# A change to a kernel

A Trainium2 kernel in raw Bass. Each change is traced through the code before it is run; then its result is given, and at the end why.

## The inputs

From the reference program:

~~~python
kernel_name = 'mk_recurrent_d2_jaxref_r8_dc5f8d'
~~~

The reference program's inputs, by name, type and shape:

~~~text
L0_attn_x: float32 [2, 1024, 128]
L0_attn_WQ: float32 [128, 128]
L0_attn_WK: float32 [128, 128]
L0_attn_WV: float32 [128, 128]
L0_attn_WO: float32 [128, 128]
L0_ffn_gate: float32 [128, 8]
L0_ffn_experts_w1: float32 [8, 128, 512]
L0_ffn_experts_w2: float32 [8, 512, 128]
L0_ffn_experts_w3: float32 [8, 128, 512]
L1_attn_W_omega: float32 [128, 128]
L1_attn_b_omega: float32 [128]
L1_attn_log_scale: float32 [128]
L1_attn_ln_gamma: float32 [512]
L1_attn_ln_beta: float32 [512]
L1_attn_W1: float32 [256, 512]
L1_attn_b1: float32 [256]
L1_attn_W2: float32 [128, 256]
L1_attn_b2: float32 [128]
L1_ffn_router_w: float32 [128, 8]
L1_ffn_w0_kernel: float32 [8, 128, 688]
L1_ffn_w1_kernel: float32 [8, 128, 688]
L1_ffn_wo_kernel: float32 [8, 688, 128]
~~~

## The kernel

This version passes the check below. Parts that the changes do not touch are left out, as marked.

~~~python
from contextlib import ExitStack
import numpy as np
import concourse.bass as bass
from concourse import mybir
ALU = mybir.AluOpType
ACT = mybir.ActivationFunctionType
F32 = mybir.dt.float32
BF16 = mybir.dt.bfloat16
I32 = mybir.dt.int32
I16 = mybir.dt.int16
AX_X = mybir.AxisListType.X
P = 128
B, S, D = 2, 1024, 128
T = B * S
NT = T // P
H, DK = 16, 8
HG = 4
NG = B * (H // HG)
QT = S // P
E = 8
# ... lines 21 to 24 left out
KR = 9 * DK
# ... lines 26 to 34 left out
SCALE = float(DK) ** -0.5
# ... lines 36 to 38 left out
TWO_PI = 2.0 * float(np.pi)
CW1 = 6.28125
CW2 = float(np.float32(TWO_PI - CW1))
CW3 = float(np.float32(TWO_PI - CW1 - CW2))
ROUND = 12582912.0
PI_DOWN = 3.1415925
HALF_PI = float(np.float32(np.pi / 2))
# ... lines 46 to 53 left out
def exp_steps(stage):
    half, kt = STAGES[stage]
    heads = [heads_of(j, 512 - max(0, P * kt - 512 * half)) for j in range(HG)]
    return [("exp", stage, h) for h in heads if h]
def max_steps(g, i):
    steps = []
    for j in range(HG):
        for half in range(2 if i >= QT // 2 else 1):
            heads = heads_of(j, min(512, (i + 1) * P - 512 * half))
            if heads:
                steps.append(("p1", g, heads, i, half))
    return steps
# ... lines 66 to 68 left out
TALL = 96
# ... lines 70 to 74 left out
OPENING, LEAD, ROW_DELAY = 22, 40, 3
def maxima_stream():
    steps, due = [], []
    def count(step):
        steps.append(step)
        for d in due:
            d[0] -= 1
        while due and due[0][0] <= 0:
            steps.append(due.pop(0)[1])
    for g in range(NG):
        for half in range(2):
            for i in MAX_TILES[half]:
                for step in max_steps(g, i):
# ... lines 88 to 94 stand in the diff
        return []
    if turn < CHOICE_STEPS:
        return [("choice",)]
    if turn == CHOICE_STEPS + 1:
        return [("counts",)]
    return [("position",)] if CHOICE_STEPS + 2 <= turn < CHOICE_STEPS + 2 + POSITION_STEPS else []
def all_plans():
    stream = maxima_stream()
# ... lines 103 to 115 stand in the diff
        plan = []
        pair = 0
        for r in range(NS):
            exps = exp_steps(r) if k < NG else []
            for i, step in enumerate(exps):
                plan.append(step)
# ... lines 122 to 127 stand in the diff
            if not exps:
                plan += value_steps(k, r)
            if r == 2 and k > 0:
                plan.append(("turn", k - 1, 1))
            if r == 6 and k < NG:
                plan.append(("turn", k, 0))
        plans[k] = plan
    return plans
# ... lines 136 to 142 left out
def build(nc, x, WQ, WK, WV, WO, gate, w1, w2, w3, WomT, b_om, log_scale, gamma, beta, W1T, b1, W2T, b2,
          router, w0k, w1k, wok, consts, pos_rows, ids, pad_rows, spread_rows, out):
# ... lines 145 to 152 left out
    with ExitStack() as ctx:
# ... lines 154 to 167 left out
        xnT = shared[:, :]
# ... lines 169 to 171 left out
        rstd = sb("rstd", [P, 4, NT])
        rt = sb("rt", [P, 11, NT, E])
        rs = sb("rs", [P, 8, NT])
# ... lines 175 to 179 left out
        gate_sb = sb("gate_sb", [P, 2, 32])
        AW, MW = 101 * 256, 66 * 256
        arena = sb("arena", [P, AW + MW])
        def region(at, words, dt=F32):
            a = arena[:, at:at + words]
            return a if dt is F32 else a.bitcast(dt)
        QK = region(0, 12288, BF16).rearrange("p (s j o t) -> p s j o t", s=3, j=HG, o=2)
# ... lines 187 to 191 left out
        spread_w = region(23808, HG * KR, BF16).rearrange("p (w j r) -> p w j r", w=2, j=HG)
        V = region(20480, NT * H * 9).rearrange("p (n h d) -> p n h d", n=NT, h=H)
        OT = region(22784, 1024)
        mrow = region(23808, 1024, BF16).rearrange("p (s t) -> p s t", s=2)
# ... lines 196 to 200 left out
        mpart = sb("mpart", [P, 32, 2])
# ... lines 202 to 241 left out
        tmpB = region(A2 + 10240, 2048)
        cosT = region(A2 + 12288, 2048)
        sinT = region(A2 + 14336, 2048)
        h1g = region(A2 + 8192, 4096).rearrange("p (o t) -> p o t", o=2)
        banks = ctx.enter_context(nc.psum_tensor("banks", [P, 8, 512], F32))
        psE = banks[:, 0:4, :].rearrange("p (s a) c -> p s (a c)", s=2)
        psM = banks[:, 4:6, :]
        psO = banks[:, 6:8, :].rearrange("p a c -> p (a c)")
# ... lines 250 to 256 stand in the diff
            sg_done hid_done w1_now w3_now y_ps y_done f_done gated ew_free om_ps om_done
            phi_ready abs_ready trig_done ctx_ready sq_done st_ps wprep cb_ps rb_diag rb_ps
            rb_sb h1_ps h1_pre h1_act h2_ps s1_done out_done dve_chain route_op gates_exp gates_d v_ones
            r_done p2_done mem_set zero_o x2_done wg_ps wg_done el_done sqrt_in sqrt_out
            y1_done disp_ps disp_sb oh_ready dest_in sin_done u1_ps g1_ps hid1_done act1_done gate_zero lt_ps lt_sb"""
        Z = {n: sem(n) for n in names.split()}
        mrow_in = [sem(f"mrow_in{i}") for i in range(2)]
        ld_x = [sem(f"ld_x{i}") for i in range(2)]
# ... lines 265 to 285 left out
        @block.sync
        def _(sp):
            for b in range(B):
                sp.dma_start(x_in[:, QT * b:QT * b + QT, :], x_t[:, QT * b:QT * b + QT, :]).then_inc(ld_x[b], 16)
            sp.dma_start(C[:, :], consts).then_inc(Z["ld_const"], 16)
            sp.dma_start(idt[:, :], ids[:, 0:2 * NT]).then_inc(Z["ld_const"], 16)
            sp.dma_start(wqkv[:, 0, :], WQ).then_inc(Z["ld_proj"], 16)
            sp.dma_start(wqkv[:, 1, :], WK).then_inc(Z["ld_proj"], 16)
# ... lines 294 to 299 stand in the diff
            def store_parts(b):
                cols = slice(b * S, (b + 1) * S)
                sp.wait_ge(Z["rem_done"], 4 * (b + 1))
                sp.dma_start(qscr[:, :, cols], parts_q[:, :, cols]).then_inc(qk_store[b], 16)
                for a in range(3):
                    sp.dma_start(kscr[:, a, :, cols], parts_k[:, :, cols]).then_inc(qk_store[b], 16)
            def load_group(g):
                b, hq = divmod(g, H // HG)
                slot = g % 3
# ... lines 309 to 312 left out
                sp.dma_start(QK[0:KR, slot, :, 1, :],
                             bass.AP(kscr.tensor, HG * hq * KR * T + b * S,
                                     [[T, KR], [KR * T, HG], [1, S]])).then_inc(slot_in[slot], 16)
                for j in range(HG):
                    sp.dma_start(QK[0:KR, slot, j, 0, :],
                                 bass.AP(qscr.tensor, (HG * hq + j) * DK * 3 * T + b * S,
                                         [[T, 3 * DK], [0, 3], [1, S]])).then_inc(slot_in[slot], 16)
            def load_block(c, j):
                sp.dma_start(xb0[:, c, :], xs0[bass.ds(j * P, P), :]).then_inc(xb_in[c], 16)
# ... lines 322 to 336 stand in the diff
                    load_group(g + 2)
                if g == 0:
                    sp.dma_start(xs0, pad_rows).then_inc(Z["pads_in"], 16)
                elif g == 1:
                    sp.dma_start(w1_sb.rearrange("p (e i) -> p e i", e=E), w1.rearrange("e h i -> h e i")).then_inc(Z["ld_moe0"], 16)
                elif g == 2:
                    sp.dma_start(w3_sb.rearrange("p (e i) -> p e i", e=E), w3.rearrange("e h i -> h e i")).then_inc(Z["ld_moe0"], 16)
                elif g == 3:
                    sp.dma_start(w2_sb.rearrange("p (e k h) -> p e k h", e=E, k=4),
                                 w2.rearrange("e (k p) h -> p e k h", p=P)).then_inc(Z["ld_moe0"], 16)
                elif g == 4:
                    sp.dma_start(dest1[0:SLOTS1, :].rearrange("(p j) o -> p (j o)", p=P), ids[:, 2 * NT:4 * NT]).then_inc(Z["pads1_in"], 16)
                elif g == 5:
                    sp.dma_start(ys[1][0:2 * T, :], pad_rows[0:2 * T, 0:D]).then_inc(Z["pads1_in"], 16)
# ... lines 351 to 355 left out
            sp.dma_start(x1, x_t).then_inc(Z["ld_posr"], 16)
            sp.dma_start(pscale, bass.AP(pos_rows.tensor, 0, [[0, P], [1, S]])).then_inc(Z["ld_L1"], 16)
            sp.dma_start(rpos, bass.AP(pos_rows.tensor, S, [[0, P], [1, S]])).then_inc(Z["ld_L1"], 16)
            sp.dma_start(iota, bass.AP(pos_rows.tensor, 2 * S, [[0, P], [1, 512]])).then_inc(Z["ld_L1"], 16)
            sp.dma_start(WomT_sb, WomT).then_inc(Z["ld_L1"], 16)
            sp.dma_start(W1g, W1T.rearrange("(c p) o -> p c o", p=P)).then_inc(Z["ld_L1"], 16)
            sp.dma_start(W2T_sb, W2T.rearrange("(c p) o -> p c o", p=P)).then_inc(Z["ld_L1"], 16)
            sp.dma_start(b2_sb, bass.AP(b2.tensor, 0, [[0, P], [1, D]])).then_inc(Z["ld_L1"], 16)
            sp.dma_start(vecs[:, 0:1], b_om.rearrange("(p o) -> p o", o=1)).then_inc(Z["ld_L1"], 16)
            sp.dma_start(vecs[:, 1:2], log_scale.rearrange("(p o) -> p o", o=1)).then_inc(Z["ld_L1"], 16)
            sp.dma_start(vecs[:, 2:6], gamma.rearrange("(c p) -> p c", p=P), allow_slow_non_contiguous=True).then_inc(Z["ld_L1"], 16)
            sp.dma_start(vecs[:, 6:10], beta.rearrange("(c p) -> p c", p=P), allow_slow_non_contiguous=True).then_inc(Z["ld_L1"], 16)
            sp.dma_start(vecs[:, 10:12], b1.rearrange("(c p) -> p c", p=P), allow_slow_non_contiguous=True).then_inc(Z["ld_L1"], 16)
# ... lines 369 to 374 left out
            for c in range(2):
                tiles = slice(8 * c, 8 * c + 8)
                sp.dma_start(ya[:, tiles, :], ys[0][c * S:(c + 1) * S, :].rearrange("(n p) d -> p n d", p=P)).then_inc(ld_y[c], 16)
                sp.dma_start(yb[:, tiles, :], ys[0][T + c * S:T + (c + 1) * S, :].rearrange("(n p) d -> p n d", p=P)).then_inc(ld_y[c], 16)
# ... lines 379 to 397 left out
            for c in range(2):
                tiles = slice(8 * c, 8 * c + 8)
                sp.dma_start(ya[:, tiles, :], ys[1][c * S:(c + 1) * S, :].rearrange("(n p) d -> p n d", p=P)).then_inc(ld_y1[c], 16)
                sp.dma_start(yb[:, tiles, :], ys[1][T + c * S:T + (c + 1) * S, :].rearrange("(n p) d -> p n d", p=P)).then_inc(ld_y1[c], 16)
# ... lines 402 to 406 left out
        def _(pool):
            pool.memset(V, 1.0).then_inc(Z["v_ones"], 1)
            pool.memset(mpart[:, :, :], -BIG).then_inc(Z["mem_set"], 1)
            pool.memset(MP, 0.0).then_inc(Z["mem_set"], 1)
            def scatter_rows():
                for a in range(2):
                    for n in range(NT):
                        pool.wait_ge(Z["e_ready"], SCATTER_AT + 4 * (NT * a + n))
                        pool.indirect_dma_start(xs0, bass.IndirectOffsetOnAxis(ap=posn[:, a, n:n + 1], axis=0),
                                                rows[a][:, n, :], None).then_inc(Z["scattered"], 16)
            def scatter_destinations():
                for a in range(2):
                    pool.wait_ge(Z["routed"], 2 + a)
                    for n in range(NT):
                        if NT * a + n >= 4:
# ... lines 422 to 435 stand in the diff
            scatter_rows()
            def scatter_results(c, j):
                pool.wait_ge(Z["y_done"], j + 1)
                pool.nop(nofuse=True)
                pool.indirect_dma_start(ys[0], bass.IndirectOffsetOnAxis(ap=yb0[:, c, ID_META:ROW].bitcast(I32), axis=0),
                                        yb0[:, c, 0:D], None).then_inc(yb_out[c], 16)
            with pool.Fori(0, NB0 // YB0) as i:
                for c in range(YB0):
                    scatter_results(c, YB0 * i + c)
            pool.wait_ge(Z["pads1_in"], 32)
            scatter_destinations()
            pool.wait_ge(Z["dest_in"], 16)
            for e in range(E):
                pool.wait_ge(Z["y1_done"], e + 1)
                for m in range(4):
                    pool.indirect_dma_start(
                        ys[1], bass.IndirectOffsetOnAxis(ap=dest[:, 4 * e + m:4 * e + m + 1], axis=0),
                        yb1[:, e % 4, m, :], None).then_inc(y1_out[e % 4], 16)
        @block.scalar
        def _(act):
            def sqrt_of(times):
                act.wait_ge(Z["sqrt_in"], times)
                act.activation(rstd[:, 1, :], rstd[:, 0, :], ACT.Sqrt).then_inc(Z["sqrt_out"], 1)
            for b in range(B):
                act.wait_ge(Z["sqrt0_in"], b + 1)
                act.activation(rstd[:, 1, QT * b:QT * b + QT], rstd[:, 0, QT * b:QT * b + QT], ACT.Sqrt).then_inc(Z["sqrt0_out"], 1)
            act.wait_ge(Z["v_ones"], 1)
            def spread_out(copy, u):
                w, half, j = u // 2 % 2, u % 2, u // 4
                act.wait_ge(Z["sel_ps"], u + 1)
                return copy(QK[0:KR, 0, j, w, 512 * half:512 * half + 512], banks[0:KR, SPREAD_BANK[u % 4], :])
            def across_copy(c):
                act.wait_ge(Z["xT_ps"], c + 1)
                act.copy(xnT[:, 512 * c:512 * c + 512], psM[:, 0, :]).then_inc(Z["xT_sb"], 1)
            across_copy(0)
            for c in range(4):
                cols = slice(512 * c, 512 * c + 512)
                for v in (2 * c, 2 * c + 1):
                    part = (parts_q, parts_k)[v % 2]
                    act.wait_ge(Z["proj_ps"], v + 1)
                    act.copy(part[:, 0, cols], psE[:, v % 2, 0:512]).then_inc(Z["p1_done"], 1)
                if c < 3:
                    across_copy(c + 1)
                for v in (2 * c, 2 * c + 1):
                    part = (parts_q, parts_k)[v % 2]
                    act.wait_ge(Z["r_done"], v + 1)
                    act.copy(part[:, 1, cols], rem[:, v % 2, :]).then_inc(Z["p2_done"], 1)
                act.wait_ge(Z["v_ps"], c + 1)
                act.copy(V[:, 4 * c:4 * c + 4, :, 0:DK],
                         psM[:, 1, :].rearrange("p (n h d) -> p n h d", n=4, h=H)).then_inc(Z["v_sb"], 1)
            for u in range(0, 4 * HG, 2):
# ... lines 487 to 492 stand in the diff
            for k in range(NG + 1):
                for step in PLANS[k]:
                    if step[0] == "exp":
                        _, stage, heads = step
                        half, kt = STAGES[stage]
                        r, n = NS * k + stage, 512 - max(0, P * kt - 512 * half)
                        act.wait_ge(Z["e_ready"], e + 1)
                        if r >= 4:
                            act.wait_ge(Z["pv_done"], r - 3)
                        act.activation(Pr[:, r % 4, heads[0]:heads[-1] + 1, 0:n],
                                       ring_e[e % 3][:, 0:len(heads) * n].rearrange("p (j c) -> p j c", j=len(heads)), ACT.Exp,
                                       scale=SCALE).then_inc(Z["e_free"], 1)
                        e += 1
                    elif step[0] == "counts":
                        act.wait_ge(Z["gates_d"], 1)
                        act.activation(rs[:, 3, :], rs[:, 2, :], ACT.Exp).then_inc(Z["gates_exp"], 1)
                    elif step[0] == "evac":
# ... lines 510 to 513 left out
                        act.copy(OT[:, 512 * half:512 * half + 512], O).then_inc(Z["o_evac"], 1)
# ... lines 515 to 525 left out
            def gather_w3(c, j):
                if not isinstance(j, int) or j >= 2:
                    act.wait_ge(Z["u_ps"], j - 1)
                act.reg_load(w3_of[c % 2], blk_e[0:1, bass.ds(j, 1)])
                e = act.snap(w3_of[c % 2], min_val=0, max_val=E - 1)
                act.copy(w_now[:, c % 2, 1, :], w3_sb[:, bass.ds(e * 512, 512)]).then_inc(Z["w3_now"], 1)
            act.wait_ge(Z["ld_moe0"], 48)
# ... lines 533 to 559 left out
            act.wait_ge(Z["ld_L1"], 16 * 12)
            act.activation(vecs[:, 12:13], vecs[:, 1:2], ACT.Exp).then_inc(Z["el_done"], 1)
            sqrt_of(1)
            for c in range(4):
                act.wait_ge(Z["xT_ps"], 5 + c)
                act.copy(xnT[:, 512 * c:512 * c + 512], psM[:, c % 2, :]).then_inc(Z["xT_sb"], 1)
# ... lines 566 to 568 left out
            act.activation(rt[:, 1, :, :], rt[:, 1, :, :], ACT.Exp).then_inc(Z["gates_exp"], 1)
# ... lines 570 to 578 left out
            for e in range(E):
                for k in range(HT):
# ... lines 581 to 596 left out
                    elif (e, k) == (7, 1):
                        act.wait_ge(Z["sum_ps"], 1)
                        act.copy(sums[:, 0, :], psO[:, 0:512]).then_inc(Z["sum_sb"], 1)
            act.wait_ge(Z["sum_ps"], 2)
            act.copy(sums[:, 1, :], psO[:, 512:1024]).then_inc(Z["sum_sb"], 1)
# ... lines 602 to 614 left out
        def _(dve):
            link = chain(dve, "dve_chain")
            def layer_norm(src, times):
# ... lines 618 to 624 left out
                for n in range(NT):
                    ins = dve.tensor_scalar(xn[:, n, :], src[:, n, :], mv[:, n, 0:1], rstd[:, 2, n:n + 1],
                                            ALU.subtract, ALU.mult)
                ins.then_inc(Z["xn_ready"], 1)
            def root(var, times):
                dve.tensor_scalar(rstd[:, 0, :], var, EPS, None, ALU.add).then_inc(Z["sqrt_in"], 1)
                dve.wait_ge(Z["sqrt_out"], times)
                refine(slice(0, NT))
            def refine(tiles):
                var, sq, inv, t = (rstd[:, i, tiles] for i in range(4))
# ... lines 635 to 643 left out
                link(dve.tensor_reduce(t2, t1, AX_X, ALU.max))
                link(dve.tensor_tensor(onehot, t1, over_experts(t2), ALU.is_equal))
            def picked(dst, onehot, values, t):
                link(dve.tensor_tensor(t, onehot, values, ALU.mult))
                link(dve.tensor_reduce(dst, t, AX_X, ALU.add))
            R = [rt[:, i, :, :] for i in range(11)]
            r_ = [rs[:, i, :] for i in range(8)]
            tileS = [C[:, C_DUMP:C_DUMP + NT], C[:, C_DUMP + NT:C_DUMP + 2 * NT]]
# ... lines 652 to 657 stand in the diff
                for n in range(QT * b, QT * b + QT):
                    ins = dve.bn_stats(stat[:, n, :], x_in[:, n, :])
                link(ins)
                for n in range(QT * b, QT * b + QT):
                    ins = dve.bn_aggr(mv[:, n, :], stat[:, n, :])
                link(ins)
                dve.tensor_scalar(rstd[:, 0, tiles], mv[:, tiles, 1], EPS, None, ALU.add).then_inc(Z["sqrt0_in"], 1)
            def normalised(b):
                tiles = slice(QT * b, QT * b + QT)
                dve.wait_ge(Z["sqrt0_out"], b + 1)
                refine(tiles)
                for n in range(QT * b, QT * b + QT):
                    ins = dve.tensor_scalar(xn[:, n, :], x_in[:, n, :], mv[:, n, 0:1], rstd[:, 2, n:n + 1],
# ... lines 671 to 674 left out
            normalised(0).then_inc(Z["half_ready"], 1)
            normalised(1).then_inc(Z["xn_ready"], 1)
            dve.wait_ge(Z["ld_const"], 32)
# ... lines 678 to 682 left out
            dve.memset(ones_b, 1.0).then_inc(Z["bc_done"], 1)
            dve.wait_ge(Z["bc_done"], 1)
            for c in range(4):
                cols = slice(512 * c, 512 * c + 512)
                for v in (2 * c, 2 * c + 1):
                    part = (parts_q, parts_k)[v % 2]
# ... lines 689 to 692 left out
                    dve.tensor_tensor(rem[:, v % 2, :], psE[:, v % 2, 0:512], part[:, 0, cols],
                                      ALU.subtract).then_inc(Z["r_done"], 1)
                for v in (2 * c, 2 * c + 1):
                    part = (parts_q, parts_k)[v % 2]
                    dve.wait_ge(Z["p2_done"], v + 1)
                    dve.wait_ge(Z["r_done"], v + 1)
                    dve.tensor_tensor(part[:, 2, cols], rem[:, v % 2, :], part[:, 1, cols],
                                      ALU.subtract).then_inc(Z["rem_done"], 1)
                if c == 1:
                    dve.wait_ge(Z["rem_done"], 4)
                    for w, part in enumerate((parts_q, parts_k)):
                        for a in range(3):
                            ins = dve.tensor_copy(stacked[32 * a:32 * a + 32, w, :], part[0:32, a, 0:S])
                    ins.then_inc(Z["stacked_done"], 1)
            for u in range(1, 4 * HG, 2):
                w, half, j = u // 2 % 2, u % 2, u // 4
                dve.wait_ge(Z["sel_ps"], u + 1)
                dve.tensor_copy(QK[0:KR, 0, j, w, 512 * half:512 * half + 512], banks[0:KR, SPREAD_BANK[u % 4], :]).then_inc(Z["sel_d"], 1)
# ... lines 711 to 786 left out
            unit = 0
            dve.wait_ge(Z["mem_set"], 2)
            def unit_ready():
                dve.wait_ge(Z["m_ready"], unit + 1)
                return ring_m[unit % 4]
            for k in range(-1, NG + 1):
                for step in PLANS[k]:
                    if step[0] == "p1":
                        _, g, heads, i, half = step
                        n = min(512, (i + 1) * P - 512 * half)
                        ps = unit_ready()
                        part = mpart[:, :, :].rearrange("p (j i) h -> p j i h", j=HG)[:, heads[0]:heads[-1] + 1, i, half]
                        if len(heads) > 1:
                            ins = dve.tensor_reduce(part, ps[:, 0:len(heads) * n].rearrange("p (j c) -> p j c", j=len(heads)), AX_X, ALU.max)
                        elif i // 4 == half:
                            ins = dve.tensor_tensor_reduce(masked[:, unit % 4, 0:n], ps[:, 0:n], tail_mask[:, 512 - n:512], 1.0, -BIG,
                                                           ALU.add, ALU.max, part)
                        else:
                            ins = dve.tensor_reduce(part, ps[:, 0:n], AX_X, ALU.max)
# ... lines 806 to 815 stand in the diff
                        next(positions)
                    elif step[0] == "counts":
                        ps = unit_ready()
                        dve.tensor_copy(R[5], ps[:, 0:128].rearrange("p (n e) -> p n e", e=E))
                        dve.tensor_copy(R[6], ps[:, 256:384].rearrange("p (n e) -> p n e", e=E)).then_inc(Z["pre_sb"], 1)
                        dve.wait_ge(Z["pre_sb"], 1)
                        dve.sem_inc(Z["m_free"], 1)
                        unit += 1
                    elif step[0] == "negmax":
                        _, g, half = step
                        tiles = slice(4 * half, 4 * half + 4)
                        mp = MP[:, g % 2, :, :].rearrange("p (j i) c -> p j i c", j=HG)[:, :, tiles, :]
                        top, low = (msm[:, i, :].rearrange("p (j i) -> p j i", j=HG)[:, :, tiles] for i in range(2))
                        dve.wait_ge(Z["m_free"], unit)
                        link(dve.tensor_reduce(top, mpart[:, :, :].rearrange("p (j i) h -> p j i h", j=HG)[:, :, tiles, :], AX_X, ALU.max))
# ... lines 831 to 834 left out
                    elif step[0] == "maxrow":
                        _, g, half = step
                        ps = unit_ready()
                        if g >= 2:
                            dve.wait_ge(mrow_in[half], 64 * (g - 1))
                        dve.tensor_copy(mrow[:, g % 2, 512 * half:512 * half + 512], ps).then_inc(Z["mrow_ready"], 1)
                        dve.wait_ge(Z["mrow_ready"], 2 * g + half + 1)
                        dve.sem_inc(Z["m_free"], 1)
                        unit += 1
                    elif step[0] == "turn":
                        _, g, half = step
                        b, hq = divmod(g, H // HG)
                        ps = unit_ready().rearrange("p (n j c) -> p n j c", n=4, j=HG)
                        dve.wait_ge(Z["m_free"], unit)
                        link(dve.reciprocal(rc[:, :, :], ps[:, :, :, DK]))
                        n0 = QT * b + 4 * half
                        dve.tensor_tensor(attn[:, n0:n0 + 4, 32 * hq:32 * hq + 32].rearrange("p n (j d) -> p n j d", j=HG),
                                          ps[:, :, :, 0:DK], rc[:, :, :].unsqueeze(3).to_broadcast([P, 4, HG, DK]),
                                          ALU.mult).then_inc(Z["m_free"], 1)
                        unit += 1
# ... lines 855 to 870 left out
            def gather_w1(c, j):
                if not isinstance(j, int) or j >= 2:
                    dve.wait_ge(Z["u_ps"], j - 1)
                dve.reg_load(w1_of[c % 2], blk_e[0:1, bass.ds(j, 1)])
                e = dve.snap(w1_of[c % 2], min_val=0, max_val=E - 1)
                dve.tensor_copy(w_now[:, c % 2, 0, :], w1_sb[:, bass.ds(e * 512, 512)]).then_inc(Z["w1_now"], 1)
            dve.wait_ge(Z["ld_moe0"], 48)
# ... lines 878 to 897 left out
            def combine(sem_, value, c):
                tiles = slice(8 * c, 8 * c + 8)
                dve.wait_ge(sem_, value)
                dve.tensor_tensor(ya[:, tiles, :], ya[:, tiles, :], yb[:, tiles, :], ALU.add).then_inc(Z["f_done"], 1)
            def finish(layer, c):
                tiles = slice(4 * c, 4 * c + 4)
# ... lines 904 to 909 left out
            dve.wait_ge(Z["ld_posr"], 16)
            for c in range(4):
                link(finish(0, c))
            dve.wait_ge(Z["scattered"], 32 * NT)
            dve.wait_ge(Z["rows_ready"], 1)
            layer_norm(x1, 1)
            dve.wait_ge(Z["el_done"], 1)
            dve.memset(vecs[:, 13:14], HALF_PI)
            link(dve.tensor_scalar(pscale, pscale, vecs[:, 12:13], None, ALU.mult))
            dve.wait_ge(Z["cb_ps"], 1)
            link(dve.tensor_tensor(vecs[:, 14:16], psO[:, 0:2], vecs[:, 10:12], ALU.add))
# ... lines 921 to 930 stand in the diff
            link(dve.tensor_reduce(r_[0], R[1], AX_X, ALU.add))
            link(dve.reciprocal(r_[1], r_[0]))
            link(dve.tensor_tensor(R[0], R[1], over_experts(r_[1]), ALU.mult))
            first_max(R[0], r_[0], R[2], R[4], r_[4])
            link(dve.tensor_tensor(R[4], R[2], R[0], ALU.mult))
            link(dve.tensor_tensor(R[1], R[0], R[4], ALU.subtract))
            first_max(R[1], r_[1], R[3], R[4], r_[4])
            dve.tensor_copy(sel_b[:, 0, :, :], R[2])
# ... lines 939 to 947 left out
            def pair(a):
                return a.rearrange("p (g i) e -> p g i e", i=2)
            for a in range(2):
                link(dve.tensor_tensor(pair(pre[a])[:, :, 1, :], pair(pre[a])[:, :, 1, :], pair(tot[a])[:, :, 0, :], ALU.add))
            link(dve.tensor_tensor(pair(R[9])[:, :, 0, :], pair(tot[0])[:, :, 0, :], pair(tot[0])[:, :, 1, :], ALU.add))
            link(dve.tensor_scalar(pair(R[9])[:, :, 0, :], pair(R[9])[:, :, 0, :], float(C1), None, ALU.min))
            slots = C[:, C_SLOT:C_SLOT + NT * E].rearrange("p (n e) -> p n e", e=E)
            for a in range(2):
                if a == 1:
                    for i in range(2):
                        link(dve.tensor_tensor(pair(pre[1])[:, :, i, :], pair(pre[1])[:, :, i, :], pair(R[9])[:, :, 0, :], ALU.add))
# ... lines 959 to 986 left out
            def summed_half(c, t, b):
                cols = slice(S * b, S * b + S)
                link(dve.tensor_tensor_scan(t[:, cols], ones_f[:, 0:1].to_broadcast([P, S]), ctxT[:, c, cols], 0.0, ALU.mult, ALU.add))
            def averaged(t):
                tv = t.rearrange("p (b t) -> p b t", b=B)
                link(dve.tensor_tensor(tv, tv, rpos.unsqueeze(1).to_broadcast([P, B, S]), ALU.mult))
            def phase_half(b):
                cols = slice(S * b, S * b + S)
                dve.wait_ge(Z["om_done"], 4)
                link(dve.tensor_tensor_scan(tmpB[:, cols], ones_f[:, 0:1].to_broadcast([P, S]), tmpA[:, cols], 0.0, ALU.mult, ALU.add))
# ... lines 997 to 1003 left out
            def recurrence(e, k):
# ... lines 1005 to 1019 left out
                elif (e, k) == (2, 3):
                    dve.wait_ge(Z["sin_done"], 1)
                    link(dve.tensor_tensor(ctxT[:, 1, :], xnT, sinT, ALU.mult))
# ... lines 1023 to 1028 left out
                elif (e, k) == (3, 3):
                    dve.wait_ge(Z["trig_done"], 1)
                    link(dve.tensor_tensor(ctxT[:, 0, :], xnT, cosT, ALU.mult))
# ... lines 1032 to 1049 left out
            def context_norm():
# ... lines 1051 to 1058 left out
                for n in range(NT):
                    ins = dve.tensor_scalar(sinT[:, P * n:P * n + P], ident, rstd[:, 2, n:n + 1], None, ALU.mult)
# ... lines 1061 to 1081 left out
            def scaled(u):
                c, o = divmod(u, 2)
                cols = slice(512 * c, 512 * c + 512)
# ... lines 1085 to 1087 left out
            def attended(c):
                dve.wait_ge(Z["h2_ps"], c + 1)
                tiles = slice(4 * c, 4 * c + 4)
# ... lines 1091 to 1093 left out
            def weighted(c):
                tiles = slice(8 * c, 8 * c + 8)
# ... lines 1096 to 1114 left out
        def _(pe):
            def across(n, dst):
                return pe.transpose(dst, xn[:, n, :], ident)
            pe.wait_ge(Z["ld_const"], 32)
            pe.wait_ge(Z["ld_proj"], 64)
            pe.wait_ge(Z["half_ready"], 1)
            def across_chunk(c):
                if c == 2:
                    pe.wait_ge(Z["xn_ready"], 1)
                for n in range(4):
                    ins = across(4 * c + n, psM[:, 0, P * n:P * n + P])
                ins.then_inc(Z["xT_ps"], 1)
            across_chunk(0)
            for c in range(4):
                cols = slice(512 * c, 512 * c + 512)
                pe.wait_ge(Z["xT_sb"], c + 1)
                for v in (2 * c, 2 * c + 1):
                    if v >= 2:
                        pe.wait_ge(Z["r_done"], v - 1)
                    pe.matmul(psE[:, v % 2, 0:512], wqkv[:, v % 2, :], xnT[:, cols], start=True, stop=True).then_inc(Z["proj_ps"], 1)
                if c < 3:
                    across_chunk(c + 1)
                if c:
                    pe.wait_ge(Z["v_sb"], c)
                for n in range(4):
# ... lines 1140 to 1149 stand in the diff
                pe.matmul(ps[:, 0:n], before_b, chosen, start=True, stop=True)
                pe.matmul(ps[:, 256:256 + n], ones_b, chosen, start=True, stop=True).then_inc(Z["pre_ps"], 1)
            pe.wait_ge(Z["ld_spread"], 16)
            pe.wait_ge(Z["stacked_done"], 1)
            for u in range(4 * HG):
                w, half, j = u // 2 % 2, u % 2, u // 4
                if 2 <= u < 4:
                    pe.wait_ge(Z["r_done"], 5 + u)
                elif u >= 4:
                    pe.wait_ge(Z["sel_d" if u % 2 else "sel_a"], u // 2 - 1)
                pe.matmul(banks[0:KR, SPREAD_BANK[u % 4], :], spread_w[0:3 * HG * DK, w, j, :],
                          stacked[0:3 * HG * DK, w, 512 * half:512 * half + 512], start=True, stop=True).then_inc(Z["sel_ps"], 1)
            pe.wait_ge(Z["v_sb"], 4)
            pe.wait_ge(Z["rem_done"], 8)
            pe.wait_ge(Z["bc_done"], 1)
            pe.wait_ge(Z["mem_set"], 2)
            pe.wait_ge(Z["sel_a"], 2 * HG)
            pe.wait_ge(Z["sel_d"], 2 * HG)
            unit = 0
            e = 0
            loaded = -1
            def unit_free():
# ... lines 1172 to 1183 stand in the diff
                        half, kt = STAGES[stage]
                        q, slot = max(P * kt, 512 * half), k % 3
                        n = 512 * half + 512 - q
                        if kt == 0 and heads[0] == 0:
                            pe.wait_ge(mrow_in[half], 64 * (k + 1))
                        if e >= 3:
                            pe.wait_ge(Z["e_free"], e - 2)
                        for at, j in enumerate(heads):
                            ins = pe.matmul(ring_e[e % 3][:, at * n:at * n + n], QK[:, slot, j, 1, P * kt:P * kt + P],
                                            QK[:, slot, j, 0, q:q + n], start=True, stop=kt // 4 != half)
                            if kt // 4 == half:
                                ins = pe.matmul(ring_e[e % 3][:, at * n:at * n + P], upper_b, ident_b, start=False, stop=True)
                        ins.then_inc(Z["e_ready"], 1)
                        e += 1
                    elif step[0] == "p1":
                        _, g, heads, i, half = step
                        slot = g % 3
                        if g > loaded:
                            if g > 0:
                                pe.wait_ge(slot_in[slot], 16 * (HG + 1) * (g // 3 + (slot > 0)))
                            loaded = g
# ... lines 1205 to 1219 stand in the diff
                        pe.wait_ge(Z["pre_ps"], 1)
                        pe.sem_inc(Z["m_ready"], 1)
                        unit += 1
                    elif step[0] == "maxrow":
                        _, g, half = step
                        pe.wait_ge(Z["mp_ready"], 2 * g + half + 1)
                        ps = unit_free()
                        for i in range(4):
                            for j in range(HG):
                                ins = pe.matmul(ps[32 * j:32 * j + 32, P * i:P * i + P],
                                                MP[:, g % 2, j * QT + 4 * half + i, :], ident_b, start=True, stop=True)
                        ins.then_inc(Z["m_ready"], 1)
                        unit += 1
                    elif step[0] == "pv":
# ... lines 1234 to 1240 left out
                        elif kt == 0:
                            pe.wait_ge(Z["zero_o"], 1)
                        for j in range(HG):
                            ins = pe.matmul(O[32 * j:32 * j + DK + 1, q:512], V[:, QT * b + kt, HG * hq + j, :],
                                            Pr[:, r % 4, j, 0:512 - q], start=(kt == 0), stop=(kt == 4 * half + 3))
                        ins.then_inc(Z["pv_done"], 1)
                    elif step[0] == "turn":
                        _, g, half = step
                        pe.wait_ge(Z["o_evac"], 2 * g + half + 1)
                        ps = unit_free()
                        for n in range(4):
                            q = P * (4 * half + n)
                            ins = pe.transpose(ps[:, P * n:P * n + P], OT[:, q:q + P], ident)
                        ins.then_inc(Z["turned"], 1)
                        pe.wait_ge(Z["turned"], 2 * g + half + 1)
                        pe.sem_inc(Z["m_ready"], 1)
                        unit += 1
            pe.wait_ge(Z["m_free"], unit)
# ... lines 1259 to 1264 left out
            def read_expert(c, j):
                pe.reg_load(expert[c % 4], blk_e[0:1, bass.ds(j, 1)])
# ... lines 1267 to 1278 left out
            def down(c, j):
# ... lines 1280 to 1283 left out
                for k in range(4):
                    ins = pe.matmul(psO[:, 512:512 + D], hT0[:, c % 2, P * k:P * k + P],
                                    w2_sb[:, bass.ds(e * 512 + k * P, P)], start=(k == 0), stop=(k == 3))
                ins.then_inc(Z["y_ps"], 1)
            pe.wait_ge(Z["ld_moe0"], 48)
# ... lines 1289 to 1321 left out
            pe.wait_ge(Z["ld_L1"], 16 * 12)
# ... lines 1323 to 1328 left out
            pe.wait_ge(Z["xn_ready"], 2)
            for c in range(4):
                if c >= 2:
                    pe.wait_ge(Z["xT_sb"], 4 + c - 1)
                for n in range(4):
                    ins = across(4 * c + n, psM[:, c % 2, P * n:P * n + P])
                ins.then_inc(Z["xT_ps"], 1)
            for c in range(4):
                pe.wait_ge(Z["xT_sb"], 5 + c)
                ins = pe.matmul(psE[32 * c:32 * c + 32, 0, 0:512], gate_sb[:, 1, :], xnT[:, 512 * c:512 * c + 512],
# ... lines 1339 to 1343 left out
            ins.then_inc(Z["lg_ps"], 1)
            counts(1, 256, psM[:, 1, :])
            pe.wait_ge(Z["ld_L1"], 16 * 12)
            for c in range(4):
                pe.matmul(psE[:, c // 2, 512 * (c % 2):512 * (c % 2) + 512], WomT_sb, xnT[:, 512 * c:512 * c + 512],
# ... lines 1349 to 1385 left out
            def moments(a, src):
# ... lines 1387 to 1391 left out
                ins.then_inc(Z["sum_ps"], 1)
# ... lines 1393 to 1402 left out
            for a in range(2):
                pe.wait_ge(Z["sum_sb"], a + 1)
# ... lines 1405 to 1445 left out
def shape_constants():
    p = np.arange(P)
    n = np.arange(NT)
    c = np.zeros((P, C_W), np.float32)
    c[:, C_ID:C_ID + P] = np.eye(P)
    c[:, C_UP:C_UP + P] = np.where(p[None, :] > p[:, None], -BIG, 0.0)
    c[:, C_LT:C_LT + P] = p[:, None] < p[None, :]
    c[:, C_SEL:C_SEL + E] = E - np.arange(E)
    c[:, C_K128:C_K128 + 16] = P * np.arange(16)
    c[:, C_BLK:C_BLK + NB0] = np.arange(NB0)
    slot = np.arange(E)[None, :] * C1 + 1 + 0 * n[:, None]
    c[:, C_SLOT:C_SLOT + NT * E] = slot.reshape(-1)[None, :]
# ... lines 1458 to 1460 left out
    c[:, C_GRP:C_GRP + NT] = (g % 2) * 2048 + g // 2 - 1.0 / 16.0
    t = np.arange(1, S + 1, dtype=np.float64)
    pos = np.stack([1.0 / np.sqrt(t), 1.0 / t, t]).astype(np.float32)
    ids = np.concatenate([n[None, :] * P + p[:, None], T + n[None, :] * P + p[:, None],
                          2 * T + p[:, None] * 2 * NT + np.arange(2 * NT)[None, :]], 1).astype(np.int32)
    spread = np.zeros((3, HG, DK, 2, HG, DK, 3, 3), np.int16)
    for j in range(HG):
        for d in range(DK):
# ... lines 1469 to 1475 stand in the diff
def kernel(**inputs):
    import numpy as _np
    import concourse.bacc as _bacc
    from concourse import mybir as _mybir
    from concourse.bass_utils import run_bass_kernel_spmd as _run
    nc = _bacc.Bacc("TRN2", target_bir_lowering=False, num_devices=1)
    arrays, args = {}, {}
# ... lines 1483 to 1491 left out
    out = nc.dram_tensor("out_0_dram", (B, S, D), _mybir.dt.float32, kind="ExternalOutput").ap()
    a = [args[n] for n in _INS]
    order = [a[0], a[1], a[2], a[3], a[4], a[5], a[6], a[7], a[8]] + a[9:]
    build(nc, *order, args["consts"], args["pos_rows"], args["ids"], args["pad_rows"], args["spread_rows"], out)
    r = _run(nc, [arrays], core_ids=[0])
    return r.results[0]["out_0_dram"]
~~~

## The check

Each version is built for the chip and then run in the instruction-level simulator with its race detector on. The run must end, and the outputs must be finite and agree with the reference within bounds. A version can fail by a data race, a semaphore race, a deadlock, NaN or inf, wrong values, a read of memory that it has not written, or a refusal by the build. The simulator fills memory that was never written with NaN and refuses most reads of bytes that still belong to an earlier tile.

## Change 1, to the kernel above

~~~diff
--- before.py
+++ after.py
@@ -88,7 +88,9 @@
                     count(step)
             steps.append(("negmax", g, half))
             due.append([ROW_DELAY, ("maxrow", g, half)])
-    return steps + [d[1] for d in due]
+    for d in due:
+        steps += [("pad",)] * d[0] + [d[1]]
+    return steps
 def routing_step(k, pair):
     turn = 12 * (k - 1) + pair // 3
     if k < 1 or pair % 3 != 1 or pair // 3 >= 12:
@@ -103,13 +105,14 @@
     place = [0, 0]
     def maxima(upto):
         part = []
-        while place[0] < len(stream) and (place[1] < upto or stream[place[0]][0] != "p1"):
+        while place[0] < len(stream) and (place[1] < upto or stream[place[0]][0] not in ("p1", "pad")):
             step = stream[place[0]]
             place[0] += 1
-            place[1] += step[0] == "p1"
-            part.append(step)
+            place[1] += step[0] in ("p1", "pad")
+            if step[0] != "pad":
+                part.append(step)
         return part
-    plans = {-1: maxima(14) + [("logits",)] + maxima(OPENING)}
+    plans = {-1: maxima(OPENING)}
     half0 = exp_units(QT // 2)
     n = 0
     for k in range(NG + 1):
@@ -122,6 +125,8 @@
                 n += 1
                 plan += maxima(OPENING + (LEAD + half0 - OPENING) * n // half0 if n < half0 else n + LEAD)
                 plan += routing_step(k, pair)
+                if k == 0 and pair % 4 == 3 and pair < 16:
+                    plan.append(("logits", pair // 4))
                 pair += 1
                 if i == (len(exps) - 1) // 2:
                     plan += value_steps(k, r)
@@ -250,7 +255,7 @@
         ring_e = [banks[:, i, :] for i in range(3)]
         ring_m = [banks[:, 3 + i, :] for i in range(4)]
         O = banks[:, 7, :]
-        names = """sum_ps sum_sb ld_const bc_done zeros_in tall_set half_ready sqrt0_in sqrt0_out ld_spread stacked_done sel_ps sel_a sel_d ld_proj ld_moe0 ld_posr ld_L1 pads_in pads1_in xn_ready xT_ps xT_sb proj_ps
+        names = """sum_ps sum_sb ld_const bc_done rows_in half_ready sqrt0_in sqrt0_out ld_spread stacked_done sel_ps sel_a sel_d ld_proj ld_moe0 ld_posr ld_L1 pads_in pads1_in xn_ready xT_ps xT_sb proj_ps
             p1_done rem_done v_ps v_sb ld_gate lg_ps lg_sb selb_ready pre_ps pre_sb routed
             m_ready m_free e_ready e_free pv_done o_evac turned mp_ready mrow_ready
             aT_ps aT_sb s_ps s_done rows_ready scattered blkpos_ready a_ps a_sb g_ps u_ps
@@ -294,6 +299,12 @@
             sp.dma_start(wqkv[:, 2, :], WV).then_inc(Z["ld_proj"], 16)
             sp.dma_start(wo_sb, WO).then_inc(Z["ld_proj"], 16)
             sp.dma_start(region(23808, HG * KR, I16)[0:3 * HG * DK, :], spread_rows[0:3 * HG * DK, :]).then_inc(Z["ld_spread"], 16)
+            fill = region(0, 12288, I16).rearrange("p (s j o t) -> p s j o t", s=3, j=HG, o=2)
+            for s in range(3):
+                for rows_at, o, value in ((slice(KR, P), 0, 0), (slice(KR, TALL), 1, 0), (slice(TALL, P), 1, 2)):
+                    sp.dma_start(fill[rows_at, s, :, o, :],
+                                 bass.AP(spread_rows.tensor, (3 * HG * DK + value) * 2 * HG * KR,
+                                         [[0, rows_at.stop - rows_at.start], [0, HG], [1, S]])).then_inc(Z["rows_in"], 16)
             sp.wait_ge(Z["gate_zero"], 1)
             sp.dma_start(gate_sb[:, 0, 0:E], gate).then_inc(Z["ld_gate"], 16)
             sp.dma_start(gate_sb[:, 1, 0:E], router).then_inc(Z["ld_gate"], 16)
@@ -322,15 +333,12 @@
             store_parts(0)
             load_group(1)
             store_parts(1)
-            zero_rows = region(0, 12288, I16).rearrange("p (s m t) -> p s m t", s=3, t=S)
-            for s in range(3):
-                sp.dma_start(zero_rows[KR:TALL, s, :, :],
-                             bass.AP(spread_rows.tensor, 3 * HG * DK * 2 * HG * KR, [[0, TALL - KR], [0, 2 * HG], [1, S]])).then_inc(Z["zeros_in"], 16)
             for g in range(NG):
-                sp.wait_ge(Z["tall_set"], 2 * min(g + 1, 3))
+                if g == 0:
+                    sp.wait_ge(Z["rows_in"], 16 * 9)
                 for half in range(2):
                     sp.wait_ge(Z["mrow_ready"], 2 * g + half + 1)
-                    for j in range(HG):
+                    for j in range(HG if g + half else 2):
                         sp.dma_start(QK[TALL:TALL + 3, g % 3, j, 0, 512 * half:512 * half + 512],
                                      mrow[32 * j:32 * j + 3, g % 2, 512 * half:512 * half + 512]).then_inc(mrow_in[half], 16)
                 if 2 <= g + 2 < NG:
@@ -422,14 +430,6 @@
                             pool.wait_ge(Z["hid1_done"], (2 * (NT * a + n) - 4) // 3)
                         pool.indirect_dma_start(dest1, bass.IndirectOffsetOnAxis(ap=posn[:, a, n:n + 1], axis=0),
                                                 idt[:, NT * a + n:NT * a + n + 1], None).then_inc(Z["scattered"], 16)
-            pool.wait_ge(Z["mem_set"], 2)
-            pool.wait_ge(Z["sel_ps"], 4 * HG)
-            for s in range(3):
-                if s:
-                    pool.wait_ge(Z["tall_set"], 2 * s)
-                pool.memset(QK[TALL:P, s, :, 1, :], 1.0).then_inc(Z["tall_set"], 1)
-                pool.wait_ge(Z["tall_set"], 2 * s + 1)
-                pool.memset(QK[TALL:P, s, :, 0, :], 0.0).then_inc(Z["tall_set"], 1)
             pool.wait_ge(Z["pads_in"], 16)
             pool.wait_ge(Z["routed"], 1)
             pool.wait_ge(Z["rows_ready"], 1)
@@ -487,6 +487,12 @@
                 spread_out(act.copy, u).then_inc(Z["sel_a"], 1)
             act.wait_ge(Z["xn_ready"], 1)
             act.copy(rows[1][:, :, 0:D], xn).then_inc(Z["rows_ready"], 1)
+            act.wait_ge(Z["mem_set"], 1)
+            act.activation(rs[:, 3, 0:2], mpart[:, 0, :], ACT.Exp)
+            act.wait_ge(Z["rows_in"], 16 * 9)
+            act.wait_ge(Z["mrow_ready"], 1)
+            for j in (2, 3):
+                act.dma_start(QK[TALL:TALL + 3, 0, j, 0, 0:512], mrow[32 * j:32 * j + 3, 0, 0:512]).then_inc(mrow_in[0], 16)
             act.wait_ge(qk_store[0], 64)
             act.wait_ge(qk_store[1], 64)
             e = 0
@@ -652,6 +658,7 @@
             dve.memset(gate_sb[:, :, :], 0.0).then_inc(Z["gate_zero"], 1)
             dve.memset(ones_d[:, :], 1.0 / 512.0)
             link(dve.memset(ones_f[:, :], 1.0))
+            dve.memset(O, 0.0).then_inc(Z["zero_o"], 1)
             def moments(b):
                 tiles = slice(QT * b, QT * b + QT)
                 dve.wait_ge(ld_x[b], 16)
@@ -806,10 +813,12 @@
                         ins.then_inc(Z["m_free"], 1)
                         unit += 1
                     elif step[0] == "logits":
-                        dve.wait_ge(Z["lg_ps"], 1)
-                        dve.tensor_copy(rt[:, 0, :, :], O[:, 0:NT * E].rearrange("p (n e) -> p n e", e=E)).then_inc(Z["lg_sb"], 1)
-                        dve.wait_ge(Z["lg_sb"], 1)
-                        dve.memset(O, 0.0).then_inc(Z["zero_o"], 1)
+                        c = step[1]
+                        ps = unit_ready()
+                        dve.tensor_copy(rt[:, 0, 4 * c:4 * c + 4, :], ps[:, 0:4 * E].rearrange("p (n e) -> p n e", e=E)).then_inc(Z["lg_sb"], 1)
+                        dve.wait_ge(Z["lg_sb"], c + 1)
+                        dve.sem_inc(Z["m_free"], 1)
+                        unit += 1
                     elif step[0] == "choice":
                         next(choice)
                     elif step[0] == "position":
@@ -921,10 +930,10 @@
             for c in range(4):
                 ins = dve.tensor_scalar(W1g[:, c, :], W1g[:, c, :], vecs[:, 2 + c:3 + c], None, ALU.mult)
             ins.then_inc(Z["wprep"], 1)
-            dve.wait_ge(Z["lg_ps"], 2)
+            dve.wait_ge(Z["lg_ps"], 1)
             dve.tensor_copy(R[0].rearrange("p (c n) e -> p c n e", c=4),
                             psM[:, 0, :].rearrange("p (n c r) -> p c n r", n=4, c=4)[:, :, :, 0:E]).then_inc(Z["lg_sb"], 1)
-            dve.wait_ge(Z["lg_sb"], 2)
+            dve.wait_ge(Z["lg_sb"], 5)
             link(dve.tensor_reduce(r_[0], R[0], AX_X, ALU.max))
             dve.tensor_tensor(R[1], R[0], over_experts(r_[0]), ALU.subtract).then_inc(Z["gates_d"], 1)
             dve.wait_ge(Z["gates_exp"], 2)
@@ -1140,10 +1149,6 @@
                     ins = pe.matmul(psM[:, 1, P * n:P * n + P], xnT[:, 512 * c + P * n:512 * c + P * n + P], wqkv[:, 2, :],
                                     start=True, stop=True)
                 ins.then_inc(Z["v_ps"], 1)
-            def logits(ps):
-                for n in range(NT):
-                    ins = pe.matmul(ps[:, E * n:E * n + E], xnT[:, P * n:P * n + P], gate_sb[:, 0, 0:E], start=True, stop=True)
-                ins.then_inc(Z["lg_ps"], 1)
             def counts(l, n, ps):
                 pe.wait_ge(Z["selb_ready"], l + 1)
                 chosen = sel_b[:, 0:n // 128, :, :].rearrange("p a n e -> p (a n e)")
@@ -1172,12 +1177,8 @@
                 if unit >= 4:
                     pe.wait_ge(Z["m_free"], unit - 3)
                 return ring_m[unit % 4]
+            pe.wait_ge(Z["rows_in"], 16 * 9)
             for k in range(-1, NG + 1):
-                rows_p1 = KR if k < 0 else TALL
-                if k == 0:
-                    pe.wait_ge(Z["zeros_in"], 48)
-                if 0 <= k < 3:
-                    pe.wait_ge(Z["tall_set"], 2 * k + 2)
                 for step in PLANS[k]:
                     if step[0] == "exp":
                         _, stage, heads = step
@@ -1205,15 +1206,20 @@
                         n = min(512, (i + 1) * P - 512 * half)
                         ps = unit_free()
                         for at, j in enumerate(heads):
-                            ins = pe.matmul(ps[:, at * n:at * n + n], QK[0:rows_p1, slot, j, 0, P * i:P * i + P],
-                                            QK[0:rows_p1, slot, j, 1, 512 * half:512 * half + n], start=True, stop=len(heads) == 1)
+                            ins = pe.matmul(ps[:, at * n:at * n + n], QK[0:TALL, slot, j, 0, P * i:P * i + P],
+                                            QK[0:TALL, slot, j, 1, 512 * half:512 * half + n], start=True, stop=len(heads) == 1)
                             if len(heads) > 1:
                                 ins = pe.matmul(ps[:, at * n + n - P:at * n + n], ident_b, upper_b, start=False, stop=True)
                         ins.then_inc(Z["m_ready"], 1)
                         unit += 1
                     elif step[0] == "logits":
                         pe.wait_ge(Z["ld_gate"], 32)
-                        logits(O)
+                        ps = unit_free()
+                        for n in range(4):
+                            q = P * (4 * step[1] + n)
+                            ins = pe.matmul(ps[:, E * n:E * n + E], xnT[:, q:q + P], gate_sb[:, 0, 0:E], start=True, stop=True)
+                        ins.then_inc(Z["m_ready"], 1)
+                        unit += 1
                     elif step[0] == "counts":
                         ps = unit_free()
                         counts(0, 128, ps)
@@ -1469,7 +1475,8 @@
             for a in range(3):
                 spread[a, j, d, 0, j, d, a, :] = 0x3F80
                 spread[a, j, d, 1, j, d, :, a] = 0x3F80
-    spread = np.concatenate([spread.reshape(3 * HG * DK, 2 * HG * KR), np.zeros((2, 2 * HG * KR), np.int16)])
+    spread = np.concatenate([spread.reshape(3 * HG * DK, 2 * HG * KR), np.zeros((2, 2 * HG * KR), np.int16),
+                             np.full((2, 2 * HG * KR), 0x3F80, np.int16)])
     pads = np.zeros((NB0 * P, ROW), np.float32)
     pads.view(np.int32)[:, ID_META] = 2 * T + np.arange(NB0 * P)
     return {"consts": c, "pos_rows": pos, "ids": ids, "pad_rows": pads, "spread_rows": spread}
~~~

### Trace

1. The diff, in order.
 - `maxima_stream` pads late rows with `("pad",)`; `maxima` counts pads and drops them.
 - `plans[-1]` becomes `maxima(OPENING)`. `("logits", c)` moves into plan 0 at pairs 3, 7, 11, 15.
 - Semaphores `zeros_in` and `tall_set` go; `rows_in` comes.
 - SP fills QK rows 72..127 with nine early DMAs from `spread_rows`. The old zero DMAs, and Pool's memsets with their waits, go.
 - The SP mrow loop issues 2 instead of 4 DMAs at g=0, half 0; ACT issues j=2,3.
 - ACT gains an Exp that reads `mpart[:, 0, :]` into `rs[:, 3, 0:2]`.
 - DVE zeroes `O` (bank 7) early. Logits use a `ring_m` unit; `lg_ps` and `lg_sb` counts change.
 - PE waits `rows_in` once, and p1 always reads 96 rows.
 - `spread` gains two rows of 0x3F80.

2. Fill source. `spread` has 96 rows of 2*4*72 = 576 int16, then zeros in rows 96, 97 and ones in 98, 99. `value` 0 starts at row 96, `value` 2 at row 98. Each reads S = 1024 elements of the 1152 in its pair, so nothing runs out of bounds. Destinations for each slot are o=0 rows 72..127 zero, o=1 rows 72..95 zero, and o=1 rows 96..127 one, each [n, 4, 1024]. A repeated source is allowed. The result matches the former memsets.

3. Fill ordering. `load_group` and `spread_out` write rows 0..71, which are disjoint. Nine DMAs give 144, the value that PE, SP and ACT wait for. PE's wait stands before plan -1, so rows 72..95 exist for the first p1 reading `QK[0:TALL, ...]`. The removed Pool waits (`mem_set` 2, `sel_ps` 16) guarded only the removed memsets. Could an early tensor such as `x_in` share words 0..12287? The lines placing it are left out, so this remains undecided.

4. Split mrow DMA. `mrow_in[0]` gets 2*16 from SP and 2*16 from ACT at g=0, which is 64. PE waits `64 * (k + 1)`, or 64 at k=0. Could g=1's increments meet that wait early? SP issues g=1 only at `mrow_ready` 3. Its `maxrow` comes in plan 0 after PE has passed the first exp's wait, and PE is in order. The wait is therefore met by the intended four.

5. Deadlock on ACT? Its `mrow_ready` 1 wait needs `("maxrow", 0, 0)` in plan -1. With the natural packing (512 columns per step), half 0 has 1+2+4+4 = 11 p1 steps. The row follows 3 p1 later, at 14, within OPENING = 22. Plan -1 needs only PE and DVE, plus `sel_a` 8, which ACT posts earlier in its stream. SP's stores do not depend on ACT. No cycle appears.

6. Logits units. PE does `unit_free`, four [128, 8] matmuls, `m_ready` +1 and `unit` +1. DVE does `unit_ready`, a copy, a wait on `lg_sb` c+1, `m_free` +1 and `unit` +1. Both walk the same plan, so the counts agree. `lg_sb` is 4 after c=3 and 5 in the second layer, where `lg_ps` is first incremented, matching the new waits. Choice steps start at k=1, after c=3. Whether `shared` is reused before pair 15 lies in unprinted lines.

7. `O` memset. It precedes `moments` on DVE and posts `zero_o`. Printed users of bank 7 are pv, which waits for `zero_o`, and perhaps `SPREAD_BANK`. Spread matmuls wait for `stacked_done`, posted later by DVE, so even that sharing is ordered and leaves finite data. VectorE may write fp32 to PSUM.

8. The new ACT Exp:
`act.wait_ge(Z["mem_set"], 1)`
`act.activation(rs[:, 3, 0:2], mpart[:, 0, :], ACT.Exp)`
Is the read initialised? Pool's first `mem_set` increment is on the mpart memset, and -BIG through Exp gives 0. That half closes.

9. Who writes `mpart[:, 0, :]` next? `mpart` is viewed "(j i) h", so row 0 is j=0, i=0. The p1 step for i=0, half 0, with heads starting at 0, stores `part = ...[:, heads[0]:heads[-1] + 1, i, half]`, which includes `mpart[:, 0, 0]`. It must occur before `negmax(0, 0)`, which reduces tiles 0..3, so it is in plan -1.

10. Is that DVE write ordered after the ACT read? DVE waits for `mem_set` 2 and `m_ready`. PE posts the latter after `v_sb` 4, `rem_done` 8, `bc_done`, `mem_set` 2, `sel_a` 8, `sel_d` 8 and `rows_in` 144. The only ACT increments among these are `v_sb` and `sel_a`. ACT posts the eighth `sel_a` at u=14, before `act.copy(rows[1][:, :, 0:D], xn)` and before the Exp. So PE and DVE can start p1 while ACT is still in that 2048-element copy.

11. Could an unprinted DVE wait close it? The Exp carries no `then_inc`. The next ACT increment in the stream is the mrow DMA's `mrow_in[0]`, behind `act.wait_ge(Z["mrow_ready"], 1)`. `mrow_ready` 1 comes from DVE's maxrow, which follows the i=0 write on DVE. Any wait for an ACT event after the Exp would thus come too late or deadlock. The engines are independent processors ordered only by semaphores, as the Trainium skill's architecture page states. The read of `mpart[:, 0, 0]` and the DVE write are unordered on every schedule.

12. Effect on values. The Exp's result in `rs[:, 3, 0:2]` is overwritten by the `counts` Exp on the same engine, so output values would probably survive. The conflict remains a true read against write on the same SBUF bytes.

13. Weighing. The fill, the split DMA, logits and `O` close on printed lines, apart from two placements that are not shown. The `mpart` read against DVE's first p1 reductions has no ordering edge and arises in plan -1, ahead of anything later. The forecast is a data race on `mpart` between ACT and DVE.

Verdict before the run: it fails with a data race (chance of passing: 8 in 100).

### Result

The version failed with a data race.

~~~text
RaceCondition: Single-core race (core 0)
WRITE(mpart) without proper synchronization with prior op READ(mpart) which is Activation instruction #36, but this WRITE is only synchronized with Activation instructions through #34.
Prior Instruction I-887 : ACT Activation wait:S[mem_set]>=1 out=[dt.float32@rs_set+48:[[128, 128], [1, 2]]] in=[dt.float32@mpart_set:[[64, 128], [1, 2]], 0, 1, 0] func=ActivationFunctionType.Exp 
Current Instruction I-2396 : DVE TensorReduce wait:S[m_ready]>=5 out=[dt.float32@mpart_set:[[64, 128], [16, 4]]] in=[dt.float32@banks_set+1536:[[4096, 128], [128, 4], [1, 128]]] op=AluOpType.max axis=AxisListType.X  update:S[m_free]++1
~~~

## Trying a fix

Steps 9 to 11 found this fault: Activation #36 is the unsignalled Exp that reads `mpart`; I-2396 is DVE's four-head reduction into row i=0, ordered only through Activation #34. The Exp needs an initialised source that no p1 step rewrites; the loaded identity columns of `C` serve.

~~~diff
--- before.py
+++ after.py
@@ -488,6 +488,6 @@
             act.wait_ge(Z["xn_ready"], 1)
             act.copy(rows[1][:, :, 0:D], xn).then_inc(Z["rows_ready"], 1)
-            act.wait_ge(Z["mem_set"], 1)
-            act.activation(rs[:, 3, 0:2], mpart[:, 0, :], ACT.Exp)
+            act.wait_ge(Z["ld_const"], 32)
+            act.activation(rs[:, 3, 0:2], C[:, C_ID:C_ID + 2], ACT.Exp)
             act.wait_ge(Z["rows_in"], 16 * 9)
             act.wait_ge(Z["mrow_ready"], 1)
~~~

ACT no longer reads `mpart`, so the reported pair is gone. Both `ld_const` DMAs give the awaited 32, and the identity holds only 0 and 1, so Exp stays finite. No printed line rewrites `C` after its load. The output in `rs` is overwritten by the `counts` Exp, much later on ACT. The remaining risk is a second fault hidden behind the first, likely in the unprinted placement of `shared` under the later logits. Chance of passing: 82 in 100.

The patched version passed the check.

The run confirms that the `mpart` race is gone and that no second fault stops this check; the patched version was not run on a chip. The patch cures the fault by removing the read and gives up nothing of the change: the Exp stays in place. Another place to mend, which was not run, is a `then_inc` on the Exp that PE awaits before plan -1, which would hold the first p1 steps behind ACT's `rows[1]` copy.

## Why change 1 failed

A write must be ordered behind an earlier read, and the architecture page says that engines are ordered only through semaphores. A wait on the buffer's memset orders the read after that memset and nothing after the read. Before the change, the printed lines touch `mpart` only from Pool and DVE, and between these two engines DVE's wait for `mem_set` 2 was order enough.

The order is open on a chip too, but probably without harm: the `counts` Exp rewrites `rs[:, 3, :]`, and the repair puts another value there and still passes. A chip was not run.

The trace in hindsight. Steps 9 to 11 decided it: the overlap at `mpart[:, 0, 0]`, the eighth `sel_a` as the last ACT post that PE or DVE awaits, which comes before the Exp, and no later ACT event that could help.

Step 5 is false in "Plan -1 needs only PE and DVE, plus `sel_a` 8": PE also waits for `v_sb` 4, which ACT posts, `mem_set` 2 from Pool and `rows_in` 144 from DMAs that SP issues. Step 10 lists them, and no cycle follows. Its sentence "SP's stores do not depend on ACT" is false too: `store_parts` waits for `rem_done`, which DVE raises only after ACT's `p2_done`. ACT posts that before the new waits in its stream, so again no cycle follows.

Step 7's list of the printed users of bank 7 is incomplete: ACT's `act.copy(OT[:, 512 * half:512 * half + 512], O)` and the users of `psO` from column 512 on, in `down` and the `sums` copy, touch it as well. The patched version keeps them and passes.

Step 5's packing and the placements doubted in steps 3, 6 and 7 rested on left-out lines. The patched version keeps the fill, the split DMA, the logits and the `O` memset and passes, so in the simulator those doubts are settled. Step 12's guess that the value does not matter is supported by the repair.

To carry over. When an added instruction reads a buffer that another engine later overwrites, look for a semaphore raised by that read or by a later compute instruction of its engine, which the writer waits for, directly or through other engines. A wait on the buffer's initialisation orders only the read behind that initialisation, and the race stands even if the result of the read is discarded.
